# A change to a kernel

A Trainium2 kernel in raw Bass. Each change is traced through the code before it is run; then its result is given, and at the end why.

## The inputs

From the reference program:

~~~python
kernel_name = 'mk_conv_attn_hybrid_d2_conv_nchw384_r4_2e5aeb'
~~~

The reference program's inputs, by name, type and shape:

~~~text
x: float32 [32, 96, 32, 32]
L0_conv_qkv_w: float32 [96, 288]
L0_conv_proj_w: float32 [96, 96]
L0_conv_proj_b: float32 [96]
L0_conv_ln_g: float32 [96]
L0_conv_ln_b: float32 [96]
L0_conv_fc1_w: float32 [96, 384]
L0_conv_fc1_b: float32 [384]
L0_conv_fc2_w: float32 [384, 96]
L0_conv_fc2_b: float32 [96]
L1_attn_Wk: float32 [96, 96]
L1_attn_Wq: float32 [96, 96]
L1_attn_Wv: float32 [96, 96]
L1_attn_Wp: float32 [96, 96]
L1_attn_bp: float32 [96]
L1_ffn_W1: float32 [384, 96]
L1_ffn_b1: float32 [384]
L1_ffn_W2: float32 [96, 384]
L1_ffn_b2: float32 [96]
~~~

## The kernel

This version passes the check below. Parts that the changes do not touch are left out, as marked.

~~~python
import concourse.bass as bass
from concourse import mybir
from contextlib import ExitStack
import math
FP32 = mybir.dt.float32
BF16 = mybir.dt.bfloat16
U32 = mybir.dt.uint32
ALU = mybir.AluOpType
ACT = mybir.ActivationFunctionType
AX = mybir.AxisListType
BATCH, C, SIDE = 32, 96, 32
L = SIDE * SIDE
P = 128
TILES = L // P
BANK = 512
# ... lines 16 to 19 left out
HEADS, HD = 6, C // 6
# ... lines 21 to 24 left out
STACK = 6 * HD
# ... lines 26 to 28 left out
NEG = -1.0e30
# ... lines 30 to 34 left out
def _above(sem_wait, sem, value):
    if not isinstance(value, int) or value > 0:
        sem_wait(sem, value)
def _constants(nc, ctx):
    def sb(name, shape, dt=FP32):
        return ctx.enter_context(nc.sbuf_tensor(name, shape, dt))
    w = {}
    w["ident"] = sb("ident", [P, P])
    w["ident_bf"] = sb("ident_bf", [P, P], BF16)
    w["mask_queries"] = sb("mask_queries", [P, P], BF16)
# ... lines 45 to 62 left out
def prepare(nc, w, A):
    ctx = ExitStack()
    with ctx:
        def sb(name, shape, dt=FP32):
            return ctx.enter_context(nc.sbuf_tensor(name, shape, dt))
        def sem(name):
            return ctx.enter_context(nc.semaphore(name))
# ... lines 70 to 95 left out
        bank = [ctx.enter_context(nc.psum_tensor(f"prep{i}", [P, BANK], FP32)) for i in range(8)]
# ... lines 97 to 121 left out
        with nc.Block() as block:
# ... lines 123 to 129 left out
            def _(pool):
# ... lines 131 to 134 left out
                link(pool.affine_select(out=w["ident"][:, :], in_=w["ident"][:, :], compare_op=ALU.not_equal,
                                        fill=1.0, base=0, pattern=[[-1, P]], channel_multiplier=1), 2)
                link(pool.memset(w["ident_bf"][:, :], 0.0), 3)
                link(pool.affine_select(out=w["ident_bf"][:, :], in_=w["ident_bf"][:, :], compare_op=ALU.not_equal,
                                        fill=1.0, base=0, pattern=[[-1, P]], channel_multiplier=1), 4)
                link(pool.memset(w["mask_queries"][:, :], 0.0), 5)
                link(pool.affine_select(out=w["mask_queries"][:, :], in_=w["mask_queries"][:, :],
                                        compare_op=ALU.is_ge, fill=NEG, base=0, pattern=[[-1, P]],
                                        channel_multiplier=1), 6)
                n = 6
                for name, size, value in (("group_mean", GN_CH, 1.0 / GN_CH),
# ... lines 146 to 148 left out
                    link(pool.affine_select(out=v, in_=v, compare_op=ALU.is_ge, fill=0.0, base=0,
                                            pattern=[[-size, C // size], [0, size]], channel_multiplier=1), n + 2)
                    link(pool.affine_select(out=v, in_=v, compare_op=ALU.is_ge, fill=0.0, base=size - 1,
                                            pattern=[[size, C // size], [0, size]], channel_multiplier=-1), n + 3)
                    n += 3
                link(pool.memset(w["centre"][:, :], -1.0 / C), n + 1)
                link(pool.affine_select(out=w["centre"][:, :], in_=w["centre"][:, :], compare_op=ALU.not_equal,
                                        fill=1.0 - 1.0 / C, base=0, pattern=[[-1, C]], channel_multiplier=1), n + 2)
                assert n + 2 == MADE
            @block.vector
            def _(dve):
# ... lines 160 to 170 left out
                link(dve.tensor_scalar(g_fc1[:, :], fc1_raw[:, :], lng[:, 0:1], None, ALU.mult))
# ... lines 172 to 185 left out
                link(dve.tensor_reduce(s1[:, :], w1_t[:, 0:GROUPS * gs1].rearrange("p (g n) -> p g n", n=gs1),
                                       AX.X, ALU.add))
                link(dve.tensor_reduce(s2[:, :, :], w2_t[:, :, 0:GROUPS * gs2].rearrange("p k (g n) -> p k g n", n=gs2),
                                       AX.X, ALU.add))
                link(dve.tensor_reduce(sp2[:, :], s2[:, :, :].rearrange("p k g -> p g k"), AX.X, ALU.add))
# ... lines 191 to 205 left out
            def _(pe):
# ... lines 207 to 218 left out
                for k in range(CHUNKS):
                    mm = pe.transpose(bank[7][:, k * C:(k + 1) * C], w2_raw[:, k * P:(k + 1) * P], idn[0:C, 0:C])
                mm.then_inc(products, 1)
# ... lines 222 to 227 left out
def _pipeline(eng, body, items, stages, unroll, ahead=0):
    first = -(-(stages + 2) // unroll) * unroll
    count = (items - ahead - first) // unroll
    last = first + count * unroll
    def peeled(i):
        body(i, i % unroll, i // unroll, lambda s: 0 <= i - s < items)
    for i in range(-ahead, first):
        peeled(i)
    with eng.Fori(0, count) as k:
        for r in range(unroll):
            body(k * unroll + (first + r), r, k + first // unroll, lambda s: True)
    for i in range(last, items + stages - 1):
        peeled(i)
def _dmas(lap, slot, back, slots):
    return (lap + ((slot - back) // slots + 1)) * 16
def conv_block(nc, w, x_in, x1, rows):
    with ExitStack() as ctx:
        def sb(name, shape, dt=FP32):
            return ctx.enter_context(nc.sbuf_tensor("cb_" + name, shape, dt))
        def sem(name):
            return ctx.enter_context(nc.semaphore("cb_" + name))
        X = sb("x", [C, 2, L])
        XR = sb("x_again", [C, 2, L])
        X1 = sb("x1", [C, 2, L])
        XS = sb("xs", [C, 2, L])
# ... lines 253 to 256 left out
        QKV = sb("qkv", [P, 2, TILES, 4 * C])
# ... lines 258 to 264 left out
        KH = sb("k_hat", [P, 2, TILES, C])
        XN = sb("xn", [P, 2, TILES, C])
# ... lines 267 to 272 left out
        OH = sb("o_hat", [P, TILES, C])
        AM = sb("attn_matrix", [C, C])
        MM = sb("query_matrix", [C, C])
        XNT = sb("xn_t", [C, L])
        OHT = sb("o_hat_t", [C, L])
# ... lines 278 to 286 left out
        def part(slot, n):
            return PK[:, slot, :, :].bitcast(BF16).rearrange("p r (m d) -> p r m d", d=HD)[:, :, n:n + 6:5, :]
        pq, pt, pf, po = (ctx.enter_context(nc.psum_tensor("cb_ps_" + n, [P, 2 * BANK], FP32))
                          for n in ("qkv", "turn", "hidden", "out"))
        KV, M_, G_ = po[0:C, 0:C], po[0:C, C:2 * C], po[0:C, 2 * C:2 * C + 3]
# ... lines 292 to 300 left out
        S = {n: sem(n) for n in names}
        def halves(ps):
            return ps[:, :].rearrange("p (a n) -> p a n", a=2)[:, :, 0:4 * C]
        with nc.Block() as block:
            @block.sync
            def _(sp):
                def body(i, r, lap, on):
                    if on(-1):
                        _above(sp.wait_ge, S["xs_ready"], i)
                        sp.dma_start(X[:, (r + 1) % 2, :], x_in[i + 1]).then_inc(x_loaded[(r + 1) % 2], 16)
                    if on(3):
                        _above(sp.wait_ge, S["x1_ready"], i - 4)
# ... lines 313 to 326 left out
            def _(dve):
                def body(i, r, lap, on):
                    q = (r + 1) % 2
                    if on(5):
                        dve.wait_ge(S["a_copied"], TILES * (i - 4))
                        dve.tensor_reduce(AVS[:, :], ASQ[:, :, :], AX.X, ALU.add).then_inc(S["a_sums"], 1)
                    if on(2):
                        dve.wait_ge(S["kv_done"], i - 1)
                        dve.tensor_tensor(AM[:, :], KV, w["head_blocks"][:, :], ALU.mult).then_inc(S["a_ready"], 1)
                    if on(3):
                        dve.wait_ge(S["o_squares"], i - 2)
                        dve.tensor_reduce(OS[:, :], OSQ[:, :, :].rearrange("p t (h d) -> p (t h) d", d=LIN_DIM),
                                          AX.X, ALU.add).then_inc(S["o_sums"], 1)
                        dve.wait_ge(S["o_roots"], i - 2)
                        _above(dve.wait_ge, S["ohat_ready"], i - 3)
                        dve.reciprocal(OI[:, :], OR[:, :]).then_inc(S["o_scale"], 1)
                    if on(0):
                        _above(dve.wait_ge, S["xs_ready"], i)
# ... lines 345 to 347 left out
                        dve.scalar_tensor_tensor(out=GV[:, 0:1], in0=GS[:, 0:1], scalar=GS[:, 0:1], in1=GS[:, 2:3],
                                                 op0=ALU.mult, op1=ALU.subtract).then_inc(S["gn_var"], 1)
# ... lines 350 to 352 left out
                    if on(5):
                        dve.wait_ge(S["a_roots"], i - 4)
                        _above(dve.wait_ge, S["v_ready"], i - 6)
                        dve.reciprocal(ASC[:, q, :], AVR[:, :]).then_inc(S["a_scale"], 1)
                        dve.wait_ge(S["a_scale"], i - 4)
                        _above(dve.wait_ge, S["mid_ready"], i - 5)
                        dve.tensor_tensor(AQK[:, :, :, :].rearrange("p (t j) s d -> p t (j s d)", j=HEADS),
                                          AQKV[:, q, :, 0:2 * C], _bcast(ASC[:, q, :], 2, 2 * C),
                                          ALU.mult).then_inc(S["qk_ready"], 1)
# ... lines 362 to 365 left out
                    if on(1):
                        dve.wait_ge(S["squares"], 2 * i)
                        dve.tensor_reduce(VS[:, :], SQ[:, :, 2 * C:3 * C], AX.X, ALU.add)
                        dve.tensor_reduce(NS[:, :, :],
                                          SQ[:, :, 0:2 * C].rearrange("p t (h d) -> p t h d", d=LIN_DIM),
                                          AX.X, ALU.add).then_inc(S["norm_sums"], 1)
# ... lines 372 to 375 left out
                        dve.tensor_tensor(XN[:, q, :, :], QKV[:, q, :, 3 * C:4 * C], _bcast(XRS[:, :], 2, C),
                                          ALU.mult).then_inc(S["xn_ready"], 1)
                        dve.tensor_tensor(KH[:, q, :, :].rearrange("p t (h d) -> p t h d", d=LIN_DIM),
                                          QKV[:, q, :, C:2 * C].rearrange("p t (h d) -> p t h d", d=LIN_DIM),
                                          _bcast(KR[:, :, :], 3, LIN_DIM), ALU.mult).then_inc(S["khat_ready"], 1)
                    if on(-1):
                        dve.wait_ge(x_loaded[q], _dmas(lap, r, -1, 2))
                        for a in range(2):
                            dve.bn_stats(STATS[:, a, :], X[:, q, a * BANK:(a + 1) * BANK]).then_inc(S["bn_parts"], 1)
                        dve.wait_ge(S["bn_parts"], 2 * i + 4)
                        _above(dve.wait_ge, S["g_done"], i + 1)
                    if on(3):
                        dve.wait_ge(S["out_done"], i - 2)
                        dve.wait_ge(xr_loaded[q], _dmas(lap, r, 3, 2))
                        _above(dve.wait_ge, x1_stored[q], _dmas(lap, r, 5, 2))
                        _above(dve.wait_ge, S["a_psum"], TILES * (i - 4))
                        dve.scalar_tensor_tensor(out=X1[:, q, :], in0=po[0:C, :], scalar=w["out_bias"][:, 0:1],
                                                 in1=XR[:, q, :], op0=ALU.add, op1=ALU.add).then_inc(S["x1_ready"], 1)
                    if on(-1):
                        dve.bn_aggr(MV[:, 0:2], STATS[:, :, :]).then_inc(S["bn_done"], 1)
                        dve.wait_ge(S["bn_done"], i + 2)
                        dve.scalar_tensor_tensor(out=MV[:, 2:3], in0=MV[:, 0:1], scalar=MV[:, 0:1], in1=MV[:, 1:2],
                                                 op0=ALU.mult, op1=ALU.add).then_inc(S["mv_ready"], 1)
                    if on(2):
                        dve.wait_ge(S["u_done"], i - 1)
                        dve.wait_ge(S["qv_ready"], i - 1)
                        _above(dve.wait_ge, S["ohat_ready"], i - 2)
                        dve.scalar_tensor_tensor(out=O[:, :, :].rearrange("p (a t) c -> p a (t c)", a=2),
                                                 in0=QV[:, r, :, :].rearrange("p (a t) c -> p a (t c)", a=2),
                                                 scalar=0.5, in1=halves(pf), op0=ALU.mult,
                                                 op1=ALU.add).then_inc(S["o_ready"], 1)
                    if on(0):
# ... lines 408 to 410 left out
                        _above(dve.wait_ge, S["u_done"], i - 1)
                        dve.tensor_scalar(XS[:, r, :], X[:, r, :], GS[:, 0:1], GV[:, 2:3], ALU.subtract,
                                          ALU.mult).then_inc(S["xs_ready"], 1)
                _pipeline(dve, body, BATCH, 7, 2, ahead=1)
            @block.gpsimd
            def _(pool):
                def body(i, r, lap, on):
                    q = (r + 1) % 2
                    if on(3):
                        pool.wait_ge(S["o_scale"], i - 2)
                        _above(pool.wait_ge, S["oht_psum"], i - 3)
                        pool.tensor_tensor(OH[:, :, :].rearrange("p t (h d) -> p (t h) d", d=LIN_DIM),
                                           O[:, :, :].rearrange("p t (h d) -> p (t h) d", d=LIN_DIM),
                                           _bcast(OI[:, :], 2, LIN_DIM), ALU.mult).then_inc(S["ohat_ready"], 1)
                    if on(5):
                        pool.wait_ge(S["a_scale"], i - 4)
                        _above(pool.wait_ge, rows_stored[q], _dmas(lap, r, 7, 2))
                        v = PK[:, q, :, PW:PW + HD].bitcast(FP32).rearrange("p (t j) d -> p t j d", j=HEADS)
                        pool.tensor_tensor(v, AQKV[:, q, :, 2 * C:3 * C].rearrange("p t (j d) -> p t j d", d=HD),
                                           _bcast(_bcast(ASC[:, q, :], 2, HEADS), 3, HD),
                                           ALU.mult).then_inc(S["v_ready"], 1)
                        pool.wait_ge(S["high_ready"], i - 4)
                        _above(pool.wait_ge, S["low_ready"], i - 5)
                        pool.tensor_tensor(AR1[:, :, :, :], AQK[:, :, :, :], part(q, 0),
                                           ALU.subtract).then_inc(S["rest_ready"], 1)
                    if on(1):
                        pool.wait_ge(S["norm_roots"], 2 * i)
                        pool.tensor_tensor(QV[:, q, :, :].rearrange("p t (h d) -> p t h d", d=LIN_DIM),
                                           QKV[:, q, :, 2 * C:3 * C].rearrange("p t (h d) -> p t h d", d=LIN_DIM),
                                           _bcast(NR[:, q, :, 0:8], 3, LIN_DIM), ALU.mult).then_inc(S["qv_ready"], 1)
# ... lines 441 to 445 left out
            def _(act):
                def body(i, r, lap, on):
# ... lines 448 to 461 left out
                    if on(1):
                        for t in range(TILES):
                            act.wait_ge(S["qkv_psum"], 8 * (i - 1) + t + 1)
                            act.activation(QKV[:, q, t, :], pq[:, (t % 2) * BANK:(t % 2) * BANK + 4 * C],
# ... lines 466 to 473 left out
                    if on(5):
                        act.wait_ge(S["qk_ready"], i - 4)
                        _above(act.wait_ge, rows_stored[q], _dmas(lap, r, 7, 2))
# ... lines 477 to 486 left out
                    if on(2):
                        for k in range(CHUNKS):
                            for a in range(2):
                                act.wait_ge(S["fc1_psum"], 6 * (i - 2) + 2 * k + a + 1)
                                act.activation(HT[:, r, k, a * BANK:(a + 1) * BANK], pf[:, a * BANK:(a + 1) * BANK],
                                               ACT.Silu, bias=w["fc1_bias"][:, k:k + 1]).then_inc(S["hid_ready"], 1)
                    if on(4):
                        for t in range(TILES):
                            act.wait_ge(S["a_psum"], TILES * (i - 4) + t + 1)
                            if t == 0:
                                _above(act.wait_ge, S["v_ready"], i - 5)
                                _above(act.wait_ge, S["a_sums"], i - 4)
                            act.activation(AQKV[:, r, t, :], pq[:, (t % 2) * BANK:(t % 2) * BANK + 3 * C], ACT.Copy)
                            act.activation(ASQ[:, t, :], pq[:, (t % 2) * BANK + 3 * C:(t % 2) * BANK + 4 * C],
# ... lines 501 to 503 left out
            def _(pe):
                def hidden(i, k):
                    for a in range(2):
                        if k:
                            pe.wait_ge(S["hid_ready"], 6 * (i - 2) + 2 * k + a - 1)
                        pe.matmul(pf[:, a * BANK:(a + 1) * BANK], w["fc1"][:, k * P:(k + 1) * P],
                                  XNT[:, a * BANK:(a + 1) * BANK], start=True, stop=True).then_inc(S["fc1_psum"], 1)
                def body(i, r, lap, on):
                    q = (r + 1) % 2
                    if on(2):
                        pe.wait_ge(S["xn_ready"], i - 1)
                        _above(pe.wait_ge, S["oht_ready"], i - 3)
                        for t in range(TILES):
                            mm = pe.transpose(pt[0:C, t * P:(t + 1) * P], XN[:, r, t, :], w["ident"][:, :])
                        mm.then_inc(S["xnt_psum"], 1)
# ... lines 519 to 521 left out
                    if on(2):
                        for t in range(TILES):
                            mm = pe.matmul(KV, KH[:, r, t, :], QKV[:, r, t, 2 * C:3 * C], start=(t == 0),
                                           stop=(t == TILES - 1))
                        mm.then_inc(S["kv_done"], 1)
# ... lines 527 to 530 left out
                    if on(1):
                        pe.wait_ge(S["xs_ready"], i)
                        for t in range(TILES):
# ... lines 534 to 539 left out
                            pe.matmul(pq[:, (t % 2) * BANK:(t % 2) * BANK + 4 * C], XS[:, q, t * P:(t + 1) * P],
# ... lines 541 to 545 left out
                    if on(3):
# ... lines 547 to 549 left out
                        for t in range(TILES):
                            mm = pe.transpose(pt[0:C, t * P:(t + 1) * P], OH[:, t, :], w["ident"][:, :])
                        mm.then_inc(S["oht_psum"], 1)
                    if on(2):
                        pe.wait_ge(S["xnt_ready"], i - 1)
                        _above(pe.wait_ge, S["o_ready"], i - 2)
                        hidden(i, 0)
                    if on(3):
                        if on(2):
                            pe.wait_ge(S["m_ready"], i - 1)
                        for a in range(2):
                            half = slice(a * BANK, (a + 1) * BANK)
                            for k in range(CHUNKS):
                                pe.matmul(po[0:C, half], w["fc2"][:, k, :], HT[:, q, k, half], start=(k == 0),
                                          stop=False)
                            if a == 0:
                                pe.wait_ge(S["oht_ready"], i - 2)
                            mm = pe.matmul(po[0:C, half], w["proj"][:, :], OHT[:, half], start=False, stop=True)
                        mm.then_inc(S["out_done"], 1)
                    if on(2):
                        hidden(i, 1)
                        hidden(i, 2)
                    if on(4):
                        for t in range(TILES):
                            if t >= 2:
                                pe.wait_ge(S["a_copied"], 8 * (i - 4) + t - 1)
                            elif on(1):
                                pe.wait_ge(S["qkv_copied"], 8 * (i - 1) + t + 7)
                            elif on(5):
                                pe.wait_ge(S["a_copied"], 8 * (i - 5) + t + 7)
                            pe.matmul(pq[:, (t % 2) * BANK:(t % 2) * BANK + 4 * C], X1[:, r, t * P:(t + 1) * P],
                                      w["w_attn"][:, :], start=True, stop=True).then_inc(S["a_psum"], 1)
                    if on(2):
                        pe.wait_ge(S["m_ready"], i - 1)
                        pe.wait_ge(S["hid_ready"], 6 * (i - 1))
                        for t in range(TILES):
                            c0 = (t // 4) * BANK + (t % 4) * C
                            mm = pe.matmul(pf[:, c0:c0 + C], XS[:, r, t * P:(t + 1) * P], MM[:, :], start=True,
                                           stop=True)
                        mm.then_inc(S["u_done"], 1)
                _pipeline(pe, body, BATCH, 7, 2)
def _score_units():
    half = TILES // 2
    units = [[(kb, kb, 1) for kb in range(half)], [(kb, kb, 1) for kb in range(half, TILES)]]
    units += [[(kb, half, half)] for kb in range(half)]
    units += [[(kb, kb + 1, half - 1 - kb), (TILES - 2 - kb, TILES - 1 - kb, kb + 1)] for kb in range(half - 1)]
    return units
def _quarter(qb):
    half = TILES // 2
    return qb if qb < half else TILES - 1 - qb
def causal_attention(nc, w, rows, att):
    scale = C ** -0.5
    UNITS = _score_units()
# ... lines 603 to 622 stand in the diff
            return ctx.enter_context(nc.sbuf_tensor("at_" + name, shape, dt))
        def pb(name, shape, dt=FP32):
            return ctx.enter_context(nc.psum_tensor("at_ps_" + name, shape, dt))
        def sem(name):
            return ctx.enter_context(nc.semaphore("at_" + name))
        ST = sb("stacks", [P, SLOTS, TILES, PACK], U32)
        SPREAD = sb("spread", [P, SLOTS, 2, TILES, P], BF16)
        TURNED = sb("turned", [P, SLOTS, 2, TILES, P], BF16)
# ... lines 631 to 647 stand in the diff
        max_ps = bank[:, 2 * P:2 * P + P // 2].bitcast(BF16)
        out_ps = bank[:, 0:2 * P].rearrange("p (t d) -> p t d", d=VW)
        loaded = [sem(f"loaded{i}") for i in range(SLOTS)]
# ... lines 651 to 657 stand in the diff
        dst = att.rearrange("b l (j d) -> (b l j) d", d=HD).rearrange("(h t p) d -> h p t d", t=TILES, p=P)
        with nc.Block() as block:
            @block.sync
            def _(sp):
                def body(i, r, lap, on):
                    if on(0):
                        _above(sp.wait_ge, S["spread"], i)
                        sp.dma_start(ST[:, r, :, :], src[i]).then_inc(loaded[r], 16)
                    if on(1):
                        q = (r - 1) % SLOTS
                        if not on(0):
                            sp.wait_ge(S["spread"], i)
                        sp.dma_start_transpose(TURNED[:, q, :, :, :].rearrange("p m t n -> p (m t) n"),
                                               SPREAD[:, q, :, :, :].rearrange("p m t n -> p (m t n)")
                                               ).then_inc(turned_in[q], 16)
                    if on(6):
                        q = (r - 6) % SLOTS
                        sp.wait_ge(S["out_ready"], i - 5)
                        sp.dma_start(dst[i - 6][:, 0:HALF, :], AT[:, q, 0:HALF, :]).then_inc(stored[q], 16)
                        sp.dma_start(dst[i - 6][:, HALF:TILES, :], AT[:, q, TILES - 1:HALF - 1:-1, :]
                                     ).then_inc(stored[q], 16)
                _pipeline(sp, body, NHEADS, 7, SLOTS)
                for r in range(SLOTS):
                    sp.wait_ge(stored[r], 2 * 16 * (NHEADS // SLOTS))
            @block.gpsimd
            def _(pool):
                pool.memset(V[:, :, :, HD:VW], 0.0).then_inc(S["zeros_set"], 1)
                pool.wait_ge(S["zeros_set"], 1)
                pool.memset(V[:, :, :, HD:HD + 1], 1.0)
                pool.memset(SPREAD[:, :, :, :, STACK:P], 0.0).then_inc(S["ends_set"], 1)
                pool.wait_ge(S["ends_set"], 1)
                pool.memset(SPREAD[:, :, 0, :, STACK:STACK + 2], 1.0)
# ... lines 690 to 703 stand in the diff
                        _above(pool.wait_ge, turned_in[r], _dmas(lap, r, SLOTS, SLOTS))
                        v = ST[:, r, :, PW:PW + HD].bitcast(FP32)
                        pool.tensor_tensor(V[:, r, :, 0:HD], v, ONE[:, :, :].broadcast_to([P, TILES, HD]), ALU.mult)
                        k, q = ST[:, r, :, 0:PW], ST[:, r, :, PW + HD:PACK]
                        ks, qs = (SPREAD[:, r, m, :, 0:STACK].bitcast(U32) for m in range(2))
                        h = HD // 2
                        pool.tensor_copy(ks[:, :, 0:3 * h], k)
                        pool.tensor_copy(ks[:, :, 3 * h:5 * h], k[:, :, 0:2 * h])
                        pool.tensor_copy(ks[:, :, 5 * h:6 * h], k[:, :, 0:h])
                        pool.tensor_copy(qs[:, :, 0:3 * h].rearrange("p t (m d) -> p t m d", m=3),
                                         q[:, :, 0:h].rearrange("p t (m d) -> p t m d", m=1)
                                         .broadcast_to([P, TILES, 3, h]))
                        pool.tensor_copy(qs[:, :, 3 * h:5 * h].rearrange("p t (m d) -> p t m d", m=2),
# ... lines 717 to 728 stand in the diff
                    pe.wait_ge(S["out_copied"], h + 1)
                    _above(pe.wait_ge, S["out_ready"], h)
                    if turned:
                        pe.wait_ge(S["max_copied"], h + 3)
                    for a in range(2):
                        mm = pe.transpose(bank[:, a * P:(a + 1) * P], OT[:, a * P:(a + 1) * P], w["ident"][:, :])
# ... lines 735 to 751 stand in the diff
                    _above(pe.wait_ge, S["probs"], NU * h + u - KBANKS + 1)
                    bank_k, c0 = (slot * NU + u) % KBANKS, 0
                    for kb, q0, n in UNITS[u]:
                        mm = pe.matmul(pk[:, bank_k, c0:c0 + n * P], KT[:, slot, kb * P:(kb + 1) * P],
                                       QT[:, slot, q0 * P:(q0 + n) * P], start=(c0 == 0), stop=True,
                                       skip_group_check=True)
                        c0 += n * P
                    mm.then_inc(S["k_scores"], 1)
                def values(h, slot, v):
                    u = (v + DIAG) % NU
                    if u < DIAG:
                        pe.wait_ge(S["masked"], h + 1)
                    else:
# ... lines 765 to 771 stand in the diff
                            row, col = VW * _quarter(qb), P * (qb // HALF)
                            mm = pe.matmul(pv[row:row + VW, col:col + P], V[:, slot, kb, :],
                                           probs[:, c0:c0 + P],
                                           start=(v == 0), stop=True, skip_group_check=True)
                            c0 += P
# ... lines 777 to 797 stand in the diff
                def body(i, r, lap, on):
                    for u in range(NU):
                        back, k = 3 - (u - LAG) // NU, (u - LAG) % NU
                        if on(back):
                            h, slot = i - back, (r - back) % SLOTS
                            act.wait_ge(S["k_scores"], NU * h + k + 1)
                            if k < DIAG:
                                if k == 0:
# ... lines 806 to 813 stand in the diff
                            act.wait_ge(S["max_turned"], i - 2)
# ... lines 815 to 821 stand in the diff
                        if u == OUT_COPY and on(5):
                            act.wait_ge(S["values"], NU * (i - 4))
                            act.activation(OT[:, :], pv[:, :], ACT.Copy).then_inc(S["out_copied"], 1)
# ... lines 825 to 839 stand in the diff
                            dve.wait_ge(S["recip"], i - 4)
# ... lines 841 to 852 stand in the diff
    LIMIT = QB - QEPS
    REST = BATCH - GROUPS * GB
    with ExitStack() as ctx:
        def sb(name, shape, dt=FP32):
            return ctx.enter_context(nc.sbuf_tensor("ff_" + name, shape, dt))
        def sem(name):
            return ctx.enter_context(nc.semaphore("ff_" + name))
        AR = sb("att_rows", [P, 2, TILES, C])
        X1 = sb("x1", [C, 2, L])
        AT = sb("att_t", [C, L])
        X2 = sb("x2", [C, GB, L])
        SQ = sb("squares", [P, TILES, C])
        VS = sb("var_sums", [P, TILES])
        VR = sb("var_roots", [P, TILES])
        SCALE = sb("scale", [P, TILES])
        XN = sb("xn", [P, 2, TILES, C])
        XNT = sb("xn_t", [C + 1, L])
        Y1 = sb("hidden", [P, GB, CHUNKS, L])
        Y2 = sb("ffn", [C, GB, L])
        OUT = sb("out", [C, 2, L])
        G1, G2 = sb("max1", [P, GB * CHUNKS]), sb("max2", [C, GB])
        ROW = sb("row_of_ones", [1, P])
        M1, M2 = sb("group_max1", [P, 4]), sb("group_max2", [C, 4])
        pt, py, pc, pf = (ctx.enter_context(nc.psum_tensor("ff_ps_" + n, [P, 2 * BANK], FP32))
                          for n in ("turn", "out", "centred", "hidden"))
        xc = pc[:, :].rearrange("p (a n) -> p a n", a=2)[:, :, 0:4 * C]
        a_loaded = [sem(f"att_loaded{i}") for i in range(2)]
        x_loaded = [sem(f"x1_loaded{i}") for i in range(2)]
        stored = [sem(f"stored{i}") for i in range(2)]
        names = ("ones_set att_turned att_copied y_done x2_ready xc_done squares var_sums var_roots scale xn_ready "
                 "xn_turned xnt_ready y1_psum y1_copied y1_max max1 all_max1 scale1 gelu h_ready y2_psum y2_ready "
                 "y2_max max2 all_max2 scale2 limited out_ready").split()
        S = {n: sem(n) for n in names}
        def groups(eng, body):
            body(0, lambda j: j, GB)
            with eng.Fori(1, GROUPS) as g:
                body(g, lambda j: g * GB + j, GB)
            body(GROUPS, lambda j: GROUPS * GB + j, REST)
        def first(g):
            return isinstance(g, int) and g == 0
        with nc.Block() as block:
            @block.sync
            def _(sp):
                def load(j, entry):
                    sp.dma_start(AR[:, j % 2, :, :], att[entry].rearrange("(t p) c -> p t c", p=P)
                                 ).then_inc(a_loaded[j % 2], 16)
                    sp.dma_start(X1[:, j % 2, :], x1[entry]).then_inc(x_loaded[j % 2], 16)
                def body(g, n, size):
                    for j in range(GB):
                        if not first(g):
                            sp.wait_ge(S["out_ready"], n(j + 1) - GB)
                            sp.dma_start(y_out[n(j) - GB], OUT[:, j % 2, :]).then_inc(stored[j % 2], 16)
# ... lines 905 to 918 left out
            def _(pe):
                pe.wait_ge(S["ones_set"], 2)
                def body(g, n, size):
                    full = size == GB
                    def hidden(j, k):
                        for a in range(2):
                            if k or j:
                                pe.wait_ge(S["y1_copied"], 6 * n(j) + 2 * k + a - 1)
                            pe.matmul(pf[:, a * BANK:(a + 1) * BANK], w["w1"][:, k * P:(k + 1) * P],
                                      XNT[:, a * BANK:(a + 1) * BANK], start=True, stop=True
# ... lines 929 to 934 left out
                    def spread_max(M, name, all_name, g):
                        parts = M.shape[0]
                        pe.wait_ge(S[name], 2 * g + 2)
                        pe.matmul(pc[0:parts, BANK:BANK + 1], ROW[:, 0:parts], M[0:1, 1:2], start=True, stop=True
                                  ).then_inc(S[all_name], 1)
                    for j in range(size + 2):
                        if full and j >= 2:
                            pe.wait_ge(S["xn_ready"], n(j - 1))
                            for t in range(TILES):
                                mm = pe.transpose(pt[0:C, t * P:(t + 1) * P], XN[:, j % 2, t, :], w["ident"][:, :])
                            mm.then_inc(S["xn_turned"], 1)
                        if full and 1 <= j <= size:
                            pe.wait_ge(S["x2_ready"], n(j))
                            for t in range(TILES):
                                c0 = (t // 4) * BANK + (t % 4) * C
                                mm = pe.matmul(pc[:, c0:c0 + C], X2[:, j - 1, t * P:(t + 1) * P], w["centre"][:, :],
                                               start=True, stop=True)
                            mm.then_inc(S["xc_done"], 1)
                        if j < size:
# ... lines 954 to 956 left out
                            for t in range(TILES):
                                mm = pe.transpose(pt[0:C, t * P:(t + 1) * P], AR[:, j % 2, t, :], w["ident"][:, :])
                            mm.then_inc(S["att_turned"], 1)
                        if j == 0 and not first(g):
# ... lines 961 to 964 left out
                        if j < size:
# ... lines 966 to 968 left out
                            elif not first(g):
                                pe.wait_ge(S["y2_ready"], n(0) - 1)
                            for a in range(2):
                                half = slice(a * BANK, (a + 1) * BANK)
                                mm = pe.matmul(py[0:C, half], w["wp"][:, :], AT[:, half], start=True, stop=True)
                            mm.then_inc(S["y_done"], 1)
                        if j == 0 and not first(g):
# ... lines 976 to 983 left out
                    for j in range(size):
# ... lines 985 to 987 left out
                        for k in range(CHUNKS):
                            pe.wait_ge(S["h_ready"], 3 * n(j) + k + 1)
                            for a in range(2):
                                half = slice(a * BANK, (a + 1) * BANK)
                                mm = pe.matmul(banks[0:C, half], w["w2"][:, k, :], Y1[:, j, k, half], start=(k == 0),
                                               stop=(k == CHUNKS - 1))
                        mm.then_inc(S["y2_psum"], 1)
                groups(pe, body)
            @block.scalar
            def _(act):
                def body(g, n, size):
                    full = size == GB
                    for j in range(size + 2):
# ... lines 1001 to 1013 left out
                        if full and j >= 2:
                            for k in range(CHUNKS):
                                for a in range(2):
                                    act.wait_ge(S["y1_psum"], 6 * n(j - 2) + 2 * k + a + 1)
                                    act.activation(Y1[:, j - 2, k, a * BANK:(a + 1) * BANK],
                                                   pf[:, a * BANK:(a + 1) * BANK], ACT.Copy
# ... lines 1020 to 1033 left out
            def _(dve):
                dve.memset(ROW[:, :], 1.0).then_inc(S["ones_set"], 1)
                dve.memset(XNT[C:C + 1, :], 1.0).then_inc(S["ones_set"], 1)
                def group_scale(g, entry, peak, maxima, M, name, all_name, scale_name):
                    dve.wait_ge(S[peak], entry)
                    dve.tensor_reduce(M[:, 0:1], maxima[:, :], AX.X, ALU.max).then_inc(S[name], 1)
                    dve.wait_ge(S[all_name], 2 * g + 1)
                    dve.tensor_reduce(M[0:1, 1:2], pc[0:1, 0:M.shape[0]], AX.X, ALU.max).then_inc(S[name], 1)
                    dve.wait_ge(S[all_name], 2 * g + 2)
                    dve.tensor_scalar(M[:, 2:3], pc[0:M.shape[0], BANK:BANK + 1], QEPS, 1.0 / QB, ALU.add, ALU.mult
# ... lines 1044 to 1046 left out
                def body(g, n, size):
                    full = size == GB
                    def peak1(j):
                        for k in range(CHUNKS):
                            dve.wait_ge(S["y1_copied"], 6 * n(j) + 2 * k + 2)
                            dve.tensor_reduce(G1[:, CHUNKS * j + k:CHUNKS * j + k + 1], Y1[:, j, k, :], AX.X,
                                              ALU.max, apply_absolute_value=True).then_inc(S["y1_max"], 1)
                    def output(j):
                        dve.tensor_scalar(Y2[:, j, :], Y2[:, j, :], M2[:, 3:4], LIMIT, ALU.mult, ALU.min
# ... lines 1056 to 1062 left out
                    if not first(g):
                        group_scale(g - 1, n(0), "y2_max", G2, M2, "max2", "all_max2", "scale2")
                        dve.wait_ge(S["scale2"], 2 * g)
                    for j in range(max(size + 2, GB)):
                        if not first(g) and j < GB:
                            output(j)
                        if full and 1 <= j <= size:
                            q = (j - 1) % 2
                            dve.wait_ge(S["squares"], n(j))
                            dve.tensor_reduce(VS[:, :], SQ[:, :, :], AX.X, ALU.add).then_inc(S["var_sums"], 1)
# ... lines 1073 to 1075 left out
                            for a in range(2):
                                ins = dve.tensor_tensor(XN[:, q, 4 * a:4 * a + 4, :],
                                                        xc[:, a, :].rearrange("p (t c) -> p t c", c=C),
                                                        _bcast(SCALE[:, 4 * a:4 * a + 4], 2, C), ALU.mult)
                            ins.then_inc(S["xn_ready"], 1)
                        if j < size:
                            dve.wait_ge(S["y_done"], n(j + 1))
                            if not first(g):
# ... lines 1084 to 1092 left out
                    if not first(g):
# ... lines 1094 to 1096 left out
                    for j in range(size + 1):
# ... lines 1098 to 1102 left out
                        if j:
                            dve.wait_ge(S["y2_ready"], n(j))
                            dve.tensor_reduce(G2[:, j - 1:j], Y2[:, j - 1, :], AX.X, ALU.max,
# ... lines 1106 to 1138 left out
~~~

## The check

Each version is built for the chip and then run in the instruction-level simulator with its race detector on. The run must end, and the outputs must be finite and agree with the reference within bounds. A version can fail by a data race, a semaphore race, a deadlock, NaN or inf, wrong values, a read of memory that it has not written, or a refusal by the build. The simulator fills memory that was never written with NaN and refuses most reads of bytes that still belong to an earlier tile.

## Change 1, to the kernel above

~~~diff
--- before.py
+++ after.py
@@ -603,20 +603,18 @@
     NU = len(UNITS)
     DIAG = 2
     HALF = TILES // 2
-    RING = NU - DIAG
+    WIDE = NU - DIAG
     SLOTS = 6
-    BATCH_UNITS = 3
-    KBANKS = 2
-    QBANKS = 4
-    QROWS = [(7, 0), (6, 2), (5, 0), (4, 2), (3, 0), (2, 1), (1, 2), (0, 3)]
-    QFREE = [-2, 0, 1, 2, 3, 3, 4, 4]
-    NQ = len(QROWS)
-    QSTEP = [0, 1, 2, 3, 5, 6, 7, 8]
-    LAG = 8
-    VALUES_LAG = LAG + 4
-    MAX_TURN, MAX_COPY, MAX_SEND = 3, 3, 4
-    OUT_COPY, OUT_TURN = 3, 6
-    OUT_QROW = 6
+    BATCHES = {4: (0, 1, 2, 3, 4), 8: (5, 6, 7, 8)}
+    QBANKS, KBANKS = 4, 2
+    QUNITS = [(qb, k0, min(BANK, (qb + 1) * P - k0)) for qb in range(TILES)
+              for k0 in range(0, (qb + 1) * P, BANK)]
+    NQ = len(QUNITS)
+    QSTEP = [0, 1, 2, 2, 3, 4, 5, 6, 6, 6, 7, 8]
+    LAG = 11
+    VALUES_LAG = 14
+    MAX_TURN, MAX_COPY, OUT_COPY, OUT_TURN = 2, 3, 3, 8
+    OUT_QUNIT = 11
     VW = 32
     with ExitStack() as ctx:
         def sb(name, shape, dt=FP32):
@@ -631,17 +629,18 @@
         V = sb("v", [P, SLOTS, TILES, VW])
         KT = TURNED[:, :, 0, :, :].rearrange("p s t n -> p s (t n)")
         QT = TURNED[:, :, 1, :, :].rearrange("p s t n -> p s (t n)")
-        NM = sb("neg_max", [P, 2, TILES])
+        MX = sb("unit_max", [P, 2, TILES, 2])
+        NM = sb("neg_max", [P, TILES])
         MP = sb("max_parts", [P, 2, P], BF16)
         MT = sb("max_rows", [2 * TILES, 2, P], BF16)
-        PR = sb("probs", [P, RING, BANK])
+        PR = sb("probs", [P, 2, WIDE, BANK])
         DP = sb("diag_probs", [P, 2, DIAG, BANK])
         TICK = sb("tick", [P, 2])
         RC = sb("recip", [P, TILES])
         ONE = sb("one", [P, 1, 1])
         OT = sb("out_t", [P, 2 * P])
         AT = sb("att", [P, SLOTS, TILES, HD])
-        pq = pb("queries", [P, QBANKS * BANK])
+        pq = pb("queries", [P, QBANKS, BANK])
         pk = pb("keys", [P, KBANKS, BANK])
         pv = pb("values", [P, 2 * P])
         bank = pb("turn", [P, BANK])
@@ -651,7 +650,7 @@
         stored = [sem(f"stored{i}") for i in range(SLOTS)]
         turned_in = [sem(f"turned_in{i}") for i in range(SLOTS)]
         max_in = [sem(f"max_in{i}") for i in range(SLOTS)]
-        names = ("zeros_set one_set ends_set parts_set masked spread q_scores row_max max_high max_parts max_turned "
+        names = ("zeros_set one_set ends_set parts_set max_set masked spread q_scores unit_max head_max max_high max_parts max_turned "
                  "max_copied k_scores probs values out_copied out_turned recip out_ready").split()
         S = {n: sem(n) for n in names}
         src = rows.rearrange("b l (j n) -> (b l j) n", n=PACK).rearrange("(h t p) n -> h p t n", t=TILES, p=P)
@@ -690,14 +689,6 @@
                 pool.memset(ONE[:, :, :], 1.0).then_inc(S["one_set"], 1)
                 pool.wait_ge(S["one_set"], 1)
                 def body(i, r, lap, on):
-                    if on(4):
-                        slot = (r - 4) % SLOTS
-                        pool.wait_ge(S["probs"], NU * (i - 4) + DIAG)
-                        pool.tensor_tensor(TICK[:, slot % 2:slot % 2 + 1], ONE[:, :, 0], ONE[:, :, 0], ALU.mult)
-                        blocks = DP[:, slot % 2, :, :].rearrange("p u (t n) -> p (u t) n", n=P)
-                        pool.affine_select(out=blocks, in_=blocks, compare_op=ALU.is_ge, fill=0.0, base=0,
-                                           pattern=[[0, TILES], [1, P]], channel_multiplier=-1
-                                           ).then_inc(S["masked"], 1)
                     if on(0):
                         pool.wait_ge(loaded[r], _dmas(lap, r, 0, SLOTS))
                         _above(pool.wait_ge, S["values"], NU * (i - SLOTS + 1))
@@ -717,12 +708,22 @@
                                          q[:, :, h:2 * h].rearrange("p t (m d) -> p t m d", m=1)
                                          .broadcast_to([P, TILES, 2, h]))
                         pool.tensor_copy(qs[:, :, 5 * h:6 * h], q[:, :, 2 * h:3 * h]).then_inc(S["spread"], 1)
+                    if on(4):
+                        slot = (r - 4) % SLOTS
+                        pool.wait_ge(S["probs"], NU * (i - 4) + DIAG)
+                        pool.tensor_tensor(TICK[:, slot % 2:slot % 2 + 1], ONE[:, :, 0], ONE[:, :, 0], ALU.mult)
+                        blocks = DP[:, slot % 2, :, :].rearrange("p u (t n) -> p (u t) n", n=P)
+                        pool.affine_select(out=blocks, in_=blocks, compare_op=ALU.is_ge, fill=0.0, base=0,
+                                           pattern=[[0, TILES], [1, P]], channel_multiplier=-1
+                                           ).then_inc(S["masked"], 1)
                 _pipeline(pool, body, NHEADS, 7, SLOTS)
             @block.tensor
             def _(pe):
-                def turn_max(h, slot):
+                def turn_max(h, slot, first):
                     pe.wait_ge(S["max_parts"], h + 1)
                     _above(pe.wait_ge, S["out_ready"], h - 2)
+                    if first:
+                        _above(pe.wait_ge, S["max_copied"], h)
                     pe.transpose(max_ps[:, :], MP[:, slot % 2, :], w["ident_bf"][:, :]
                                  ).then_inc(S["max_turned"], 1)
                 def turn_out(h, turned):
@@ -735,17 +736,16 @@
                     mm.then_inc(S["out_turned"], 1)
                 def query_scores(h, r, lap, u):
                     slot = (r - 2) % SLOTS
-                    qb, b0 = QROWS[u]
+                    qb, k0, n = QUNITS[u]
                     if u == 0:
                         pe.wait_ge(turned_in[slot], _dmas(lap, r, 2, SLOTS))
-                    _above(pe.wait_ge, S["row_max"], NQ * h + QFREE[u])
-                    n = (qb + 1) * P
-                    for k0 in range(0, n, BANK):
-                        m = min(BANK, n - k0)
-                        pe.matmul(pq[:, b0 * BANK + k0:b0 * BANK + k0 + m], QT[0:STACK, slot, qb * P:n],
-                                  KT[0:STACK, slot, k0:k0 + m], start=True, stop=True)
-                    pe.matmul(pq[:, b0 * BANK + n - P:b0 * BANK + n], w["ident_bf"][:, :], w["mask_queries"][:, :],
-                              start=False, stop=True, skip_group_check=True).then_inc(S["q_scores"], 1)
+                    _above(pe.wait_ge, S["unit_max"], NQ * h + u - QBANKS + 1)
+                    mm = pe.matmul(pq[:, u % QBANKS, 0:n], QT[0:STACK, slot, qb * P:(qb + 1) * P],
+                                   KT[0:STACK, slot, k0:k0 + n], start=True, stop=True)
+                    if k0 + n == (qb + 1) * P:
+                        mm = pe.matmul(pq[:, u % QBANKS, n - P:n], w["ident_bf"][:, :], w["mask_queries"][:, :],
+                                       start=False, stop=True, skip_group_check=True)
+                    mm.then_inc(S["q_scores"], 1)
                 def key_scores(h, slot, lands, u):
                     if u == 0:
                         pe.wait_ge(max_in[slot], lands)
@@ -765,7 +765,7 @@
                         pe.wait_ge(S["probs"], NU * h + u + 1)
                     if v == 0:
                         _above(pe.wait_ge, S["out_copied"], h)
-                    probs = DP[:, slot % 2, u, :] if u < DIAG else PR[:, u - DIAG, :]
+                    probs = DP[:, slot % 2, u, :] if u < DIAG else PR[:, slot % 2, u - DIAG, :]
                     c0 = 0
                     for kb, q0, n in UNITS[u]:
                         for qb in range(q0, q0 + n):
@@ -777,21 +777,21 @@
                     mm.then_inc(S["values"], 1)
                 def body(i, r, lap, on):
                     for u in range(NU):
-                        if u == MAX_TURN and on(3):
-                            turn_max(i - 3, (r - 3) % SLOTS)
                         if on(2):
                             for nq in range(NQ):
                                 if QSTEP[nq] == u:
                                     query_scores(i - 2, r, lap, nq)
+                        if u == MAX_TURN and on(3):
+                            turn_max(i - 3, (r - 3) % SLOTS, not on(6))
+                        back, v = 3 - (u - VALUES_LAG) // NU, (u - VALUES_LAG) % NU
+                        if on(back) and v in BATCHES:
+                            for x in BATCHES[v]:
+                                values(i - back, (r - back) % SLOTS, x)
+                        if u == OUT_TURN and on(5):
+                            turn_out(i - 5, on(3))
                         back, k = 3 - (u - LAG) // NU, (u - LAG) % NU
                         if on(back):
                             key_scores(i - back, (r - back) % SLOTS, _dmas(lap, r, back, SLOTS), k)
-                        back, v = 3 - (u - VALUES_LAG) // NU, (u - VALUES_LAG) % NU
-                        if on(back) and v % BATCH_UNITS == BATCH_UNITS - 1:
-                            for x in range(v - BATCH_UNITS + 1, v + 1):
-                                values(i - back, (r - back) % SLOTS, x)
-                        if u == OUT_TURN and on(5):
-                            turn_out(i - 5, on(3))
                 _pipeline(pe, body, NHEADS, 7, SLOTS)
             @block.scalar
             def _(act):
@@ -806,8 +806,8 @@
                                     _above(act.wait_ge, S["values"], NU * (h - 1))
                                 probs = DP[:, slot % 2, k, :]
                             else:
-                                _above(act.wait_ge, S["values"], NU * (h - 1) + k - DIAG + 1)
-                                probs = PR[:, k - DIAG, :]
+                                _above(act.wait_ge, S["values"], NU * (h - 2) + k - DIAG + 1)
+                                probs = PR[:, slot % 2, k - DIAG, :]
                             act.activation(probs, pk[:, (slot * NU + k) % KBANKS, :], ACT.Exp,
                                            scale=scale).then_inc(S["probs"], 1)
                         if u == MAX_COPY and on(3):
@@ -815,7 +815,6 @@
                             _above(act.wait_ge, max_in[(r - 5) % SLOTS], _dmas(lap, r, 5, SLOTS))
                             act.activation(MT[:, (r - 3) % 2, :], max_ps[0:2 * TILES, :], ACT.Copy
                                            ).then_inc(S["max_copied"], 1)
-                        if u == MAX_SEND and on(3):
                             q = (r - 3) % SLOTS
                             act.wait_ge(S["max_copied"], i - 2)
                             act.dma_start(QT[STACK:STACK + 2, q, :], MT[:, q % 2, :]).then_inc(max_in[q], 16)
@@ -825,15 +824,13 @@
                 _pipeline(act, body, NHEADS, 7, SLOTS)
             @block.vector
             def _(dve):
+                dve.memset(MX[:, :, :, :], -3.0e38).then_inc(S["max_set"], 1)
                 dve.memset(MP[:, :, :], 0.0).then_inc(S["parts_set"], 1)
+                dve.wait_ge(S["max_set"], 1)
                 dve.wait_ge(S["parts_set"], 1)
                 def body(i, r, lap, on):
-                    for u, (qb, b0) in enumerate(QROWS):
-                        if on(2):
-                            dve.wait_ge(S["q_scores"], NQ * (i - 2) + u + 1)
-                            dve.tensor_reduce(NM[:, r % 2, qb:qb + 1], pq[:, b0 * BANK:b0 * BANK + (qb + 1) * P], AX.X,
-                                              ALU.max, negate=True).then_inc(S["row_max"], 1)
-                        if u == OUT_QROW and on(5):
+                    for u, (qb, k0, n) in enumerate(QUNITS):
+                        if u == OUT_QUNIT and on(5):
                             q = (r - 5) % SLOTS
                             dve.wait_ge(S["out_turned"], i - 4)
                             dve.reciprocal(RC[:, :], out_ps[:, :, HD]).then_inc(S["recip"], 1)
@@ -841,12 +838,20 @@
                             _above(dve.wait_ge, stored[q], 2 * _dmas(lap, r, 5 + SLOTS, SLOTS))
                             dve.tensor_tensor(AT[:, q, :, :], out_ps[:, :, 0:HD], _bcast(RC[:, :], 2, HD),
                                               ALU.mult).then_inc(S["out_ready"], 1)
+                        if on(2):
+                            dve.wait_ge(S["q_scores"], NQ * (i - 2) + u + 1)
+                            dve.tensor_reduce(MX[:, r % 2, qb, k0 // BANK:k0 // BANK + 1], pq[:, u % QBANKS, 0:n], AX.X,
+                                              ALU.max).then_inc(S["unit_max"], 1)
                     if on(2):
-                        dve.wait_ge(S["row_max"], NQ * (i - 1))
+                        dve.wait_ge(S["unit_max"], NQ * (i - 1))
+                        _above(dve.wait_ge, S["max_parts"], i - 2)
+                        dve.tensor_reduce(NM[:, :], MX[:, r % 2, :, :], AX.X, ALU.max,
+                                          negate=True).then_inc(S["head_max"], 1)
+                        dve.wait_ge(S["head_max"], i - 1)
                         _above(dve.wait_ge, S["max_turned"], i - 3)
-                        dve.tensor_copy(MP[:, r % 2, 0:TILES], NM[:, r % 2, :]).then_inc(S["max_high"], 1)
+                        dve.tensor_copy(MP[:, r % 2, 0:TILES], NM[:, :]).then_inc(S["max_high"], 1)
                         dve.wait_ge(S["max_high"], i - 1)
-                        dve.tensor_tensor(MP[:, r % 2, TILES:2 * TILES], NM[:, r % 2, :], MP[:, r % 2, 0:TILES],
+                        dve.tensor_tensor(MP[:, r % 2, TILES:2 * TILES], NM[:, :], MP[:, r % 2, 0:TILES],
                                           ALU.subtract).then_inc(S["max_parts"], 1)
                 _pipeline(dve, body, NHEADS, 7, SLOTS)
 def project_and_ffn(nc, w, att, x1, y_out):
~~~

### Trace

1. Hunks in order.
- Constants: `WIDE`, `BATCHES`, `QUNITS`, new `QSTEP`, `LAG = 11`, `VALUES_LAG = 14`, turn and copy steps.
- Buffers: `MX` is new, `NM` becomes single, `PR` gets two slots, `pq` becomes `[P, 4, BANK]`.
- Semaphores: `row_max` goes; `unit_max`, `head_max`, `max_set` come.
- Pool: the masking block moves behind the spread of head i.
- Tensor: `turn_max` gains `first`; `query_scores` works one bank at a time; `values` reads `PR[:, slot % 2, ...]`; the body is reordered.
- Scalar: the `PR` reuse wait changes; the max send follows the max copy at the same step.
- Vector: a memset of `MX`, partial maxima per unit, a `head_max` reduction; output scaling moves before unit 11.

2. Constants. `_score_units` gives 2 + 4 + 3 = 9 units, so NU = 9 and WIDE = 7. `QUNITS` has one entry for each of qb 0..3 and two for each of qb 4..7, so NQ = 12. `QSTEP` has 12 entries, all within 0..8. `OUT_QUNIT = 11` is a valid index, so every head's 12 units and its output step are emitted.

3. Space. `PR` grows from 14336 to 28672 bytes per partition and `MX` is 128 bytes. With `PW` = 24 and `PACK` = 64, the large tensors come to about 110 KB, far below the limit even with the weights. `pq` is still 4 banks, `pk` 2, `pv` 1 and `bank` 1.

4. Stage arithmetic. For keys, u = 0,1 gives (u−11)//9 = −2, so back = 5, k = 7,8; u = 2..8 gives back = 4, k = 0..6. For values, u = 0..4 gives back = 5, v = 4..8; u = 5..8 gives back = 4, v = 0..3, none in `BATCHES`. So head i−5 gets values 0..4 at u = 0 and 5..8 at u = 4, nine in all. Both use the same h and slot. At the last head, 191, body 196 has on(5) true, so its drain is complete.

5. Query banks. Does a write hit a bank still being reduced? Unit u of head h is global unit g = 12h+u. It uses bank u%4, consistent across heads because 12 is a multiple of 4. The previous user is g−4, whose reduction makes `unit_max` g−3. The wait is `NQ * h + u - QBANKS + 1` = g−3, exact. The mask matmul (`start=False`) lands in the last 128 columns just written with `start=True`, so the bits are set and it adds. For qb 4, k0 = 512, n = 128, it covers columns 0..127 of that unit, the diagonal block. `q_scores` rises once per unit, on the last matmul.

6. Maxima on Vector. Is a never-written cell of `MX` read? For qb < 4 column 1 is written only by `dve.memset(MX[:, :, :, :], -3.0e38)`, waited by `max_set`; the maximum then ignores it. The reduction waits `unit_max` ≥ 12(i−1), all units of head i−2. `NM` is now single: its previous readers end with `max_parts`, and `_above(dve.wait_ge, S["max_parts"], i - 2)` covers head i−3. The copy waits `head_max` i−1. `MP[r % 2]` reuse waits `max_turned` i−3, head i−4. Shapes are [P,8,2] to [P,8], and FP32 throughout until the `MP` cast.

7. `PR` reuse. Head h, unit k overwrites head h−2's unit k, which is read as v = k−2. The wait `NU * (h - 2) + k - DIAG + 1` is the count just after that v. For k = 2 it is 9(h−2)+1, correct. `DP` waits `NU * (h - 1)` at k = 0, so head h−2 is wholly done. Writer and reader both index by slot % 2, and SLOTS = 6 keeps parity. That reuse holds.

8. Shared bank `bank`: `max_ps` and `out_ps` sit in one PSUM bank, and the Trainium skill's PSUM page says two engines on one bank and quadrant collide even at different columns. `turn_max(i-3)` waits `out_ready` i−5, so Vector has finished head i−6, the last one turned. `turn_out(i-5)` at u = 8 waits `max_copied` i−2, so Scalar has read head i−3. Can `turn_max` overwrite an uncopied `max_ps`? For i ≥ 6, PE already waited in body i−1, in `turn_out(i-6)`, for `max_copied` i−3, which is heads up to i−4. For i = 3, 4, 5 the `first` wait supplies `max_copied` ≥ h (0, 1, 2). At i = 195 on(3) is false: no new max, and the earlier copy was awaited in body 194.

9. `OT` and `pv`. Scalar rewrites `OT` after `values` ≥ 9(i−4). Those matmuls follow `turn_out(i-6)` on TensorE, and the Trainium skill's TensorE page says matmuls complete in program order, so the old read is over. `pv` at v = 0 waits `out_copied` ≥ h, which is Scalar's copy in the body before.

10. Could Scalar and TensorE lock at body i? Scalar at u = 3 does `probs` k = 1 of head i−4, the max copy, then waits all values of head i−5. TensorE emits k = 1 at u = 3, and at u = 4 puts the values before key unit 2. Those values need `probs` k = 7, 8 of head i−5 (Scalar u = 0, 1) and `masked` i−4 (pool body i−1, needing Scalar body i−1, u = 3). Key k = 1 at u = 3 needs `probs` 9(i−4), also finished at Scalar u = 1. At u = 0 the first batch needs `probs` 9h+7, finished by Scalar body i−1. No wait points forward.

11. Vector stops at unit 11 for `out_turned` i−4, given at TensorE u = 8. Query unit 11 there needs only 8 reductions of this head; `turn_out` needs `out_copied` and `max_copied`, both from Scalar u = 3. TensorE body i+1 needs `max_parts` only at u = 2; its units 0..3 at u ≤ 2 need reductions up to unit 11, the last of which follows the output. The chain advances.

12. Pool reorder. The spread of head i waits `values` 9(i−5), heads up to i−6, emitted by TensorE body i−1, whose `masked` need was met in pool body i−2. The moved mask waits `probs` 9(i−4)+2, Scalar body i, u = 3, and that needs no spread later than those already issued. The transpose of head i−1 reuses the slot of head i−7, freed by the `values` wait behind the spread.

13. Max send. Scalar waits `max_copied` i−2 before `act.dma_start`, so moving it up reads finished bytes. `MT` reuse still waits `max_in` of head i−5. The target rows 96..97 follow the transpose through `turned_in`, `q_scores`, `max_parts`. Key unit 0 waits `max_in[slot]`, with `lands` computed for back = 4.

14. Forecast. No fault was found. The riskiest new access is `turn_max` into the shared bank for early heads, closed by `_above(pe.wait_ge, S["max_copied"], h)` and later by the wait in `turn_out`. The tight new interlock of Scalar u = 3 with the values at u = 4 also closes. The version should pass.

Verdict before the run: it passes the check (chance of passing: 87 in 100).

### Result

The version passed the check. It also gave the right result on a Trainium2 chip.

## Why change 1 passed

A near version failed with a data race:

~~~text
PsumBankConflict: PSUM bank conflict (core 0): PE WRITE(at_ps_turn) and the earlier Activation READ(at_ps_turn) both use PSUM bank 7, partitions 0-31, and nothing orders them: the earlier instruction is Activation instruction #1313 and engine PE is only synchronized with Activation instructions through #1312.
Prior Instruction I-6688 : ACT Activation wait:S[at_max_turned]>=1 out=[dt.bfloat16@at_max_rows_set:[[256, 16], [1, 128]]] in=[dt.bfloat16@at_ps_turn_set+512:[[1024, 16], [1, 128]], 0, 1, 0] func=ActivationFunctionType.Copy  update:S[at_max_copied]++1
[cut]
~~~

From that version to this one:

~~~diff
--- before.py
+++ after.py
@@ -720,7 +720,9 @@
             @block.tensor
             def _(pe):
-                def turn_max(h, slot):
+                def turn_max(h, slot, first):
                     pe.wait_ge(S["max_parts"], h + 1)
                     _above(pe.wait_ge, S["out_ready"], h - 2)
+                    if first:
+                        _above(pe.wait_ge, S["max_copied"], h)
                     pe.transpose(max_ps[:, :], MP[:, slot % 2, :], w["ident_bf"][:, :]
                                  ).then_inc(S["max_turned"], 1)
@@ -781,5 +783,5 @@
                                     query_scores(i - 2, r, lap, nq)
                         if u == MAX_TURN and on(3):
-                            turn_max(i - 3, (r - 3) % SLOTS)
+                            turn_max(i - 3, (r - 3) % SLOTS, not on(6))
                         back, v = 3 - (u - VALUES_LAG) // NU, (u - VALUES_LAG) % NU
                         if on(back) and v in BATCHES:
~~~

The rule comes from the PSUM skill page and the message: two engines may not touch one bank and quadrant unordered. `max_ps` and `out_ps` share `at_ps_turn`, and `turn_max` rewrites a bank that Scalar copies.

In the kernel before the change, `LAG = 8` put key unit 0 of head i−3 at u = 8 of body i. There PE waited `max_in[slot]`, whose DMA Scalar issued after `max_copied`, so the next body's `turn_max` was ordered. With `LAG = 11` key unit 0 comes at u = 2 of the following body, behind `turn_max`.

From body 6 on, `turn_out(i-6)` in the previous body covers it by `pe.wait_ge(S["max_copied"], h + 3)`, which is i−3. Bodies 4 and 5 have no earlier `turn_out`, so `_above(pe.wait_ge, S["max_copied"], h)` under `not on(6)` supplies counts 1 and 2; body 3 needs none.

The near version lacks exactly that line. Its message shows the Activation with `wait:S[at_max_turned]>=1`, the copy of head 0 in body 3, against a PE write. That write is likely `turn_max(1, ...)` in body 4. PE being synchronized only through #1312, one short of #1313, fits. The chip run of this version also gave the right result; the near version on a chip: not run.

The trace in hindsight. Step 8 decided it: it asked whether `turn_max` could overwrite an uncopied `max_ps` and separated i = 3, 4, 5 from i ≥ 6, with counts 0, 1, 2 and i−3 that recount correctly. It did not say that `LAG = 8` had protected the old order through `max_in`. Step 3 rests on left-out lines for `PACK` = 64 and for the weights; its sum recounts to about 110 KB. The result settles the deadlock questions of steps 10 to 12 and the never-written cells of `MX` in step 6.

To carry over. When a pipeline lag moves a stage behind another on one engine, list the waits that stage had performed early, and check the first few trips separately, since a later stage that replaces the wait is not yet active there.
